# A change to a kernel

A Trainium2 kernel in raw Bass. Each change is traced through the code before it is run; then its result is given, and at the end why.

## The inputs

From the reference program:

~~~python
kernel_name = 'mk_gnn_preln_d2_gnn_r8_71c7cb'
~~~

The reference program's inputs, by name, type and shape:

~~~text
x: float32 [1024, 512]
src: int32 [16384]
dst: int32 [16384]
L0_gnn_Wq: float32 [512, 512]
L0_gnn_bq: float32 [512]
L0_gnn_Wk: float32 [512, 512]
L0_gnn_bk: float32 [512]
L0_gnn_Wv: float32 [512, 512]
L0_gnn_bv: float32 [512]
L1_gnn_W1: float32 [512, 512]
L1_gnn_b1: float32 [512]
L1_gnn_gamma: float32 [512]
L1_gnn_beta: float32 [512]
L1_gnn_W2: float32 [512, 512]
L1_gnn_b2: float32 [512]
~~~

## The kernel

This version passes the check below. Parts that the changes do not touch are left out, as marked.

~~~python
from contextlib import ExitStack
import concourse.bass as bass
from concourse import mybir
P = 128
N = 1024
D = 512
E = 16384
NT = N // P
KC = D // P
NCH = E // P
HALF = 512
UNROLL = 4
RING = 4
BLOCKS = (7, 0, 1, 2, 3, 4, 5, 6)
QUOTAS = (3, 2, 2, 2, 2, 2, 2, 1)
TURNS = ((0, 1, 2, 3), (4, 5), (6, 7))
KV_BANKS = 3
STAGE_K = 2
EXACT = 4096.0
SCALE = float(D) ** -0.5
NEG = -1.0e6
EPS = 1e-5
ALU = mybir.AluOpType
ACT = mybir.ActivationFunctionType
AX = mybir.AxisListType
# ... lines 26 to 32 left out
def gnn_kernel(nc, x, src, dst, Wq, bq, Wk, bk, Wv, bv, W1, b1, gamma, beta, W2, b2, out):
    ctx = ExitStack()
    def sb(name, shape, dt, where=ctx):
        return where.enter_context(nc.sbuf_tensor(name, shape, dt))
    def shared(*groups):
        made = []
        for g in groups:
            s = ExitStack()
            made += [sb(name, shape, dt, s) for name, shape, dt in g]
            s.close()
        return made
    def hold(name, kib):
        sb(name, [P, 256 * kib], F32)
    hT, pT, w2, g32 = shared(
        [("hT", [P, 2, KC, N], F32R)],
        [("pT", [P, 2, 2, NT, P], F32R), ("w2", [P, 2, KC, D], F32R)],
        [("g32", [P, KC, N], F32)])
    hold("region_hT", 32)
    wA, x1 = shared([("wA", [P, 2, KC, D], F32R)], [("x1", [P, NT, D], F32)])
    hold("region_wA", 16)
    wB = sb("wB", [P, 2, KC, D], F32R)
    qh, src_oh, edge_i, edge_f = shared(
        [("qh", [P, NT, 2, KC * P], F32R)],
        [("src_oh", [P, RING, UNROLL, N], BF16)],
        [("edge_i", [P, 2, P], I32), ("edge_f", [P, 2, P], F32)])
    hold("region_qh", 32)
    kT, cnt = shared([("kT", [P, 2, KC, N], F32R)], [("cnt", [P, NT, N], F32R)])
    hold("region_kT", 32)
    v, zT = shared([("v", [P, NT, 2, D], F32R)], [("zT", [P, 2, KC, N], F32R)])
    hold("region_v", 32)
    T = sb("T", [P, 2, N], F32)
    stage = sb("stage", [P, STAGE_K, D], F32)
    cnt16 = sb("cnt16", [P, NT, N], I16)
    adj = sb("adj", [P, NT, N], U8)
    xt = sb("xt", [P, 2, D], F32)
    ht, iota = shared([("ht", [P, D], F32)], [("iota", [P, N], F16)])
    hold("region_ht", 2)
    dst_oh = sb("dst_oh", [P, RING, UNROLL, P], BF16)
    ecol = sb("ecol", [P, 2, NCH], F32)
    hnT, res, res_h, adjT = shared([("hnT", [P, 2, KC * P], F32R)],
                             [("res", [P, HALF], F32R), ("res_h", [P, 2, P], F32R)],
# ... lines 74 to 91 left out
    lsum = sb("lsum", [P, 4, NT], F32)
    lnc = sb("lnc", [P, 6, NT], F32)
    deg = sb("deg", [P, NT], F32)
    dinv = sb("dinv", [P, NT], F32)
    degm = sb("degm", [P, 4], F32)
    flag = sb("flag", [1, 1], I32)
    smx = sb("smx", [P, 4, NT], F32)
    bnst = sb("bnst", [P, 2, 6], F32)
    bnag = sb("bnag", [P, NT, 2], F32)
    bnc = sb("bnc", [P, 4, KC], F32)
    lnb = sb("lnb", [P, 4, NT], F32)
    ps = ctx.enter_context(nc.psum_tensor("ps", [P, 8, HALF], F32))
    bank = lambda b: ps[:, b, :]
    sem_names = """ident_ready iota_ready consts item_raw item_biased item_hi item_lo cnt_act cnt_dve edges_in x_in0 x_in1 w_in stage_hi stage_lo bcol_in bias_in b1_in
    edge_f_ready ecol_ps ecol_ready span_ready span_max bounds_ready onehots onehots_used c_done c16
    adjT_ready adj_ps adj_evac  dinv_ready ln_sum ln_mean ln_sq ln_coef h_ready hT_ps hT_hi hT_lo
    kv_ps q_ps q_hi q_lo s_ps mask_set masked top_ready exp_done rinv_ready pT_ps p_hi p_lo
    pv_ps x1_ready bn_ready ln2_coef h2_ready h2T_ps h2T_hi h2T_lo w1_ps h1_tmp h1_hi h1_lo
    diag_ready bc_ps bc_ready cnt_ready agg1_ps g_ready gstat z_coef z_ready z_hi z_lo w2_ps h2b_tmp h2b_hi h2b_lo
    agg2_ps out_ready out_done0 out_done1 small pool_small flag_max flag_ready res_ready res_used vb_small""".split()
    S = {n: ctx.enter_context(nc.semaphore(n)) for n in sem_names}
    kv = [("k", n, c) if what == "k" else ("v", KC * n + c, 0) for n in range(2) for what in "kv" for c in range(KC)]
    behind = [kv[sum(QUOTAS[:i]):sum(QUOTAS[:i + 1])] for i in range(NT)]
    kv_bank = lambda item: 5 + kv.index(item) % KV_BANKS
    EARLY = len(TURNS[0])
    items = []
# ... lines 118 to 122 left out
    adj_bank = lambda i: 4 - i % 2
    def item_dest(item, part):
        what, n, c = item
        if what == "h":
            return hT[:, part, :, n * P:(n + 1) * P]
        return kT[:, part, c, n * HALF:(n + 1) * HALF] if what == "k" else v[:, n, part, :]
    weights = [(Wk, wA), (Wv, wB), (Wq, wA), (W1, wB), (W2, w2)]
    LOADS = KC // STAGE_K
    ACT_COUNTS, DVE_COUNTS = (0, 1, 2, 3), (4, 5, 6, 7)
    SPLIT_Q = next(i for i in range(NT) if kv[-KC - 1] in behind[i])
    block = ctx.enter_context(nc.Block())
    @block.sync
    def _(sp):
        sp.dma_start(edge_i[:, 0, :], dst.rearrange("(c j) -> c j", j=P)).then_inc(S["edges_in"], 16)
        sp.dma_start(edge_i[:, 1, :], src.rearrange("(c j) -> c j", j=P)).then_inc(S["edges_in"], 16)
        def load_x(n):
            if 2 <= n < NT + 2:
                sp.wait_ge(S["h_ready"], n - 1)
            if n >= NT + 2:
                sp.wait_ge(S["x1_ready"], n - NT - 1)
            sp.dma_start(xt[:, n % 2, :], x[(n % NT) * P:(n % NT + 1) * P, :]).then_inc(S[f"x_in{n % 2}"], 16)
        def load_w(i):
            w, _ = weights[i]
            for j in range(LOADS):
                n = i * LOADS + j
                if n:
                    sp.wait_ge(S["stage_hi"], n)
                    sp.wait_ge(S["stage_lo"], n)
                sp.dma_start(stage[:, :, :], w.rearrange("(k p) n -> p k n", p=P)[
                    :, j * STAGE_K:(j + 1) * STAGE_K, :]).then_inc(S["w_in"], 16)
        load_x(0)
        load_x(1)
        for i, b in enumerate((bq, bk, gamma, beta)):
            sp.dma_start(bcol[:, i, :], b.rearrange("(c p) -> p c", p=P),
                         allow_slow_non_contiguous=True).then_inc(S["bcol_in"], 16)
        sp.dma_start(bias_row[:, 0, :], bv.rearrange("(o n) -> o n", o=1).to_broadcast([P, D])).then_inc(S["bias_in"], 16)
        sp.dma_start(bias_row[:, 1, :], b1.rearrange("(o n) -> o n", o=1).to_broadcast([P, D])).then_inc(S["b1_in"], 16)
        for t in range(2, NT):
            load_x(t)
            if t == 3:
                load_w(0)
                load_w(1)
        load_w(2)
        for t in range(2):
            load_x(NT + t)
        load_w(3)
        sp.wait_ge(S["item_biased"], NT)
        sp.dma_start(bias_row[:, 0, :], b2.rearrange("(o n) -> o n", o=1).to_broadcast([P, D])).then_inc(S["bias_in"], 16)
        for t in range(2, NT):
            load_x(NT + t)
            if t == 3:
                load_w(4)
        for t in range(NT):
            sp.wait_ge(S["out_ready"], t + 1)
            sp.dma_start(out[t * P:(t + 1) * P, :], xt[:, t % 2, :]).then_inc(S[f"out_done{t % 2}"], 16)
        for u in range(2):
            sp.wait_ge(S[f"out_done{u}"], 16 * NT // 2)
    @block.gpsimd
    def _(pool):
        def pw(out_, in_, w):
            return pool.tensor_tensor(out_, in_, half_pow[:, 0:w], ALU.pow)
        pool.memset(ident[:, :], 0.0).then_inc(S["small"], 1)
        pool.iota(blk0[:, :], pattern=[[P, NT]], base=0, channel_multiplier=0,
                  allow_small_or_imprecise_dtypes=True)
        pool.iota(chunk1[:, 0:1], pattern=[[0, 1]], base=1, channel_multiplier=1,
                  allow_small_or_imprecise_dtypes=True)
        pool.iota(chunk1[:, 1:2], pattern=[[0, 1]], base=NCH, channel_multiplier=-1,
                  allow_small_or_imprecise_dtypes=True).then_inc(S["iota_ready"], 1)
        pool.wait_ge(S["small"], 1)
        pool.affine_select(out=ident[:, :], in_=ident[:, :], compare_op=ALU.not_equal, fill=1.0, base=0,
                           pattern=[[-1, P]], channel_multiplier=1).then_inc(S["ident_ready"], 1)
        pool.iota(iota[:, :], pattern=[[1, N]], base=0, channel_multiplier=0,
                  allow_small_or_imprecise_dtypes=True).then_inc(S["iota_ready"], 1)
        pool.memset(zerob[:, :], 0.0)
        pool.memset(half_pow[:, :], -0.5).then_inc(S["consts"], 1)
        pool.wait_ge(S["span_ready"], 1)
        pool.partition_all_reduce(spanr[:, :, :].rearrange("p a b -> p (a b)"),
                                  span[:, :, :].rearrange("p a b -> p (a b)"), P,
                                  bass.bass_isa.ReduceOp.max).then_inc(S["span_max"], 1)
        pool.wait_ge(S["ident_ready"], 1)
        pool.tensor_copy(identb[:, :], ident[:, :])
        pool.memset(ones[:, :], 1.0).then_inc(S["consts"], 1)
        n_small = [0]
        def step(ins):
            n_small[0] += 1
            ins.then_inc(S["pool_small"], 1)
            pool.wait_ge(S["pool_small"], n_small[0])
        def ln1_mean(t):
            pool.wait_ge(S["ln_sum"], t + 1)
            pool.tensor_scalar(lnc[:, 0, t:t + 1], lsum[:, 0, t:t + 1], -1.0 / D, 0.0, ALU.mult,
                               ALU.add).then_inc(S["ln_mean"], 1)
        def ln1_coef(t):
            pool.wait_ge(S["ln_sq"], t + 1)
            step(pool.tensor_scalar(lnc[:, 1, t:t + 1], lsum[:, 1, t:t + 1], 1.0 / D, EPS, ALU.mult, ALU.add))
            step(pw(lnc[:, 2, t:t + 1], lnc[:, 1, t:t + 1], 1))
            pool.tensor_tensor(lnc[:, 3, t:t + 1], lnc[:, 0, t:t + 1], lnc[:, 2, t:t + 1],
                               ALU.mult).then_inc(S["ln_coef"], 1)
        def split_w(i):
            _, w = weights[i]
            for j in range(LOADS):
                n = i * LOADS + j
                ks = slice(j * STAGE_K, (j + 1) * STAGE_K)
                pool.wait_ge(S["stage_hi"], n + 1)
                pool.tensor_tensor(w[:, 1, ks, :], stage[:, :, :], w[:, 0, ks, :].bitcast(F32),
                                   ALU.subtract).then_inc(S["stage_lo"], 1)
        def split_item(item):
            i = nth(item)
            buf = vb[:, i % 2, :]
            if item[0] == "v":
                pool.wait_ge(S["item_raw"], i)
                pool.tensor_tensor(buf, buf, bias_row[:, 0, :], ALU.add).then_inc(S["item_biased"], 1)
            pool.wait_ge(S["item_hi"], i)
            if item[0] == "h":
                buf = buf.rearrange("p (k n) -> p k n", k=KC)
            pool.tensor_tensor(item_dest(item, 1), buf, item_dest(item, 0).bitcast(F32),
                               ALU.subtract).then_inc(S["item_lo"], 1)
        for t in TURNS[0]:
            ln1_mean(t)
            ln1_coef(t)
        split_w(0)
        split_w(1)
        pool.wait_ge(S["bias_in"], 16)
        for i in range(NT):
            if 0 < i < len(TURNS):
# ... lines 247 to 260 left out
        def mask_fill(t):
            if t >= 2:
                pool.wait_ge(S["pT_ps"], t - 1)
            pool.memset(T[:, t % 2, :], NEG / SCALE).then_inc(S["mask_set"], 1)
        def ln2_coef(t):
            pool.wait_ge(S["bn_ready"], t + 1)
            step(pool.tensor_scalar(lnb[:, 0, t:t + 1], bnag[:, t, 1:2], 1.0, EPS, ALU.mult, ALU.add))
            step(pw(lnb[:, 1, t:t + 1], lnb[:, 0, t:t + 1], 1))
            step(pool.tensor_scalar(lnb[:, 2, t:t + 1], bnag[:, t, 0:1], -1.0, 0.0, ALU.mult, ALU.add))
            pool.tensor_tensor(lnb[:, 3, t:t + 1], lnb[:, 2, t:t + 1], lnb[:, 1, t:t + 1],
                               ALU.mult).then_inc(S["ln2_coef"], 1)
# ... lines 272 to 280 left out
        for c in range(KC):
# ... lines 282 to 284 left out
            if c == 0:
                pool.wait_ge(S["bcol_in"], 64)
            step(pool.tensor_tensor(bnc[:, 2, c:c + 1], bnc[:, 1, c:c + 1], bcol[:, 2, c:c + 1], ALU.mult))
            step(pool.tensor_tensor(bnc[:, 0, c:c + 1], bnag[:, c, 0:1], bnc[:, 2, c:c + 1], ALU.mult))
            pool.tensor_tensor(bnc[:, 3, c:c + 1], bcol[:, 3, c:c + 1], bnc[:, 0, c:c + 1],
                               ALU.subtract).then_inc(S["z_coef"], 1)
    @block.scalar
    def _(act):
        def split_w(i):
            _, w = weights[i]
            for j in range(LOADS):
                n = i * LOADS + j
                act.wait_ge(S["w_in"], 16 * (n + 1))
                act.activation(w[:, 0, j * STAGE_K:(j + 1) * STAGE_K, :], stage[:, :, :],
                               ACT.Copy).then_inc(S["stage_hi"], 1)
        def hT_hi(t):
            act.wait_ge(S["hT_ps"], t + 1)
            act.activation(hT[:, 0, :, t * P:(t + 1) * P], bank(turn_bank(t)).rearrange("p (k n) -> p k n", k=KC),
                           ACT.Copy).then_inc(S["hT_hi"], 1)
        def adj_out(i):
            act.wait_ge(S["adj_ps"], i + 1)
            act.activation(adj[:, :, BLOCKS[i] * P:(BLOCKS[i] + 1) * P],
                           bank(adj_bank(i)).bitcast(BF16).rearrange("p (s n) -> p s n", s=NT),
                           ACT.Copy).then_inc(S["adj_evac"], 1)
        def layer_norm(t):
            h = T[:, (t % KC) // 2, (t % 2) * D:(t % 2 + 1) * D]
            act.wait_ge(S[f"x_in{t % 2}"], 16 * (t // 2 + 1))
            if t >= KC:
                act.wait_ge(S["hT_ps"], t - KC + 1)
            act.activation(h, xt[:, t % 2, :], ACT.Copy, accum_out=lsum[:, 0, t:t + 1]).then_inc(S["ln_sum"], 1)
            act.wait_ge(S["ln_mean"], t + 1)
            act.activation(h, xt[:, t % 2, :], ACT.Square, bias=lnc[:, 0, t:t + 1],
                           accum_out=lsum[:, 1, t:t + 1]).then_inc(S["ln_sq"], 1)
            act.wait_ge(S["ln_coef"], t + 1)
            act.activation(h, xt[:, t % 2, :], ACT.Relu, bias=lnc[:, 3, t:t + 1],
                           scale=lnc[:, 2, t:t + 1]).then_inc(S["h_ready"], 1)
        def counts(i):
            b = BLOCKS[i]
            act.wait_ge(S["c_done"], i + 1)
            act.activation(cnt16[:, b, :], ps[:, 0:2, :].rearrange("p a n -> p (a n)"), ACT.Copy,
                           accum_out=deg[:, b:b + 1]).then_inc(S["c16"], 1)
        def hi_of(item):
            i = nth(item)
            act.wait_ge(*((S["item_biased"], item[1] + 1) if item[0] == "v" else (S["item_raw"], i)))
            buf = vb[:, i % 2, :]
            if item[0] == "h":
                buf = buf.rearrange("p (k n) -> p k n", k=KC)
            act.activation(item_dest(item, 0), buf, ACT.Copy).then_inc(S["item_hi"], 1)
        late = []
        def take(item):
            what, n, c = item
            i = nth(item)
            act.wait_ge(S["hT_ps"], n + 1) if what == "h" else act.wait_ge(S["kv_ps"], kv.index(item) + 1)
            if i > 2:
                act.wait_ge(S["item_lo"], i - 2)
            if what == "k":
                ins = act.activation(vb[:, i % 2, :], bank(kv_bank(item)), ACT.Identity, bias=bcol[:, 1, c:c + 1])
            else:
                ins = act.activation(vb[:, i % 2, :], bank(turn_bank(n) if what == "h" else kv_bank(item)), ACT.Copy)
            ins.then_inc(S["item_raw"], 1)
            while late:
                hi_of(late.pop())
            if what == "v":
                late.append(item)
            else:
                hi_of(item)
        for t in TURNS[0]:
            layer_norm(t)
        split_w(0)
        split_w(1)
        act.wait_ge(S["bcol_in"], 64)
        for i in range(NT):
            if i < len(TURNS):
                for t in TURNS[i]:
                    hT_hi(t) if t < EARLY else take(("h", t, 0))
            counts(i)
            if i + 1 < len(TURNS):
                for t in TURNS[i + 1]:
                    layer_norm(t)
            if i >= 2:
                adj_out(i - 2)
            for item in behind[i]:
                take(item)
# ... lines 368 to 373 left out
        def q_hi(g):
            n, c = divmod(g, KC)
            act.wait_ge(S["q_ps"], g + 1)
            act.activation(qh[:, 4 * n:4 * n + 4, 0, c * P:(c + 1) * P], bank(q_bank(g)), ACT.Identity,
                           bias=bcol[:, 0, c:c + 1]).then_inc(S["q_hi"], 1)
        for g in range(KC):
            q_hi(g)
        def softmax_exp(t):
            act.wait_ge(S["top_ready"], t + 1)
            act.activation(T[:, t % 2, :], T[:, t % 2, :], ACT.Exp, bias=smx[:, 1, t:t + 1], scale=SCALE,
                           accum_out=smx[:, 2, t:t + 1]).then_inc(S["exp_done"], 1)
        def p_hi(t):
            act.wait_ge(S["pT_ps"], t + 1)
            if t >= 2:
                act.wait_ge(S["pv_ps"], t - 1)
            act.activation(pT[:, t % 2, 0, :, :], ps[:, 4:6, :].rearrange("p a (k n) -> p (a k) n", n=P),
                           ACT.Copy).then_inc(S["p_hi"], 1)
        def h2_relu(t):
            act.wait_ge(S["ln2_coef"], t + 1)
            if t >= 1:
                act.wait_ge(S["h2T_ps"], t)
            act.activation(ht[:, :], x1[:, t, :], ACT.Relu, bias=lnb[:, 3, t:t + 1],
                           scale=lnb[:, 1, t:t + 1]).then_inc(S["h2_ready"], 1)
        def h2T_hi(t):
            act.wait_ge(S["h2T_ps"], t + 1)
            if t >= 1:
                act.wait_ge(S["w1_ps"], t)
            act.activation(hnT[:, 0, :], bank(7), ACT.Copy).then_inc(S["h2T_hi"], 1)
        def h1_hi(t):
            act.wait_ge(S["h1_tmp"], t + 1)
            act.activation(qh[:, t, 0, :], vb[:, t % 2, :], ACT.Copy, scale=dinv[:, t:t + 1]).then_inc(S["h1_hi"], 1)
        def count_parts(blocks):
            for b in blocks:
                act.activation(cnt[:, b, :], cnt16[:, b, :], ACT.Copy).then_inc(S["cnt_act"], 1)
        act.wait_ge(S["dinv_ready"], 1)
        for i in range(NT + 2):
# ... lines 410 to 417 left out
            if i == 0:
                q_hi(KC)
                q_hi(KC + 1)
            if i < NT:
                softmax_exp(i)
            if i == 0:
                act.wait_ge(S["kv_ps"], len(kv))
                split_w(3)
            if i == 3:
                act.wait_ge(S["q_ps"], 2 * KC)
                split_w(4)
            if i >= 2:
                h1_hi(i - 2)
            if i == NT - 1:
                act.wait_ge(S["s_ps"], NT)
                count_parts(ACT_COUNTS)
        act.wait_ge(S["bc_ps"], 1)
        act.activation(T[:, 1, :], ps[:, 4:6, :].rearrange("p a n -> p (a n)"), ACT.Copy).then_inc(S["bc_ready"], 1)
        for c in range(KC):
            act.wait_ge(S["z_coef"], c + 1)
            act.activation(g32[:, c, :], g32[:, c, :], ACT.Relu, bias=bnc[:, 3, c:c + 1],
                           scale=bnc[:, 2, c:c + 1]).then_inc(S["z_ready"], 1)
            act.wait_ge(S["z_ready"], c + 1)
            act.activation(zT[:, 0, c, :], g32[:, c, :], ACT.Copy).then_inc(S["z_hi"], 1)
        for t in range(NT):
            act.wait_ge(S["h2b_tmp"], t + 1)
            act.activation(qh[:, t, 0, :], vb[:, t % 2, :], ACT.Copy, scale=dinv[:, t:t + 1]).then_inc(S["h2b_hi"], 1)
    @block.vector
    def _(dve):
        n_small = [0]
        def step(ins):
            n_small[0] += 1
            ins.then_inc(S["vb_small"], 1)
            dve.wait_ge(S["vb_small"], n_small[0])
        dve.wait_ge(S["edges_in"], 32)
        dve.tensor_copy(edge_f[:, :, :], edge_i[:, :, :]).then_inc(S["edge_f_ready"], 1)
        dve.wait_ge(S["edge_f_ready"], 1)
# ... lines 455 to 472 left out
        def adj_cols(i):
            b = BLOCKS[i]
            dve.wait_ge(S["c16"], i + 1)
            if i >= 2:
                dve.wait_ge(S["adj_ps"], i - 1)
            dve.tensor_scalar(adjT[:, i % 2, :], cnt16[:, b, :], 1.0, None, ALU.min).then_inc(S["adjT_ready"], 1)
            dve.wait_ge(S["adjT_ready"], i + 1)
            dve.tensor_tensor(cnt16[:, b, b * P:(b + 1) * P], cnt16[:, b, b * P:(b + 1) * P], identb[:, :], ALU.add)
        def hT_lo(t):
            dve.wait_ge(S["hT_hi"], t + 1)
            dve.tensor_tensor(hT[:, 1, :, t * P:(t + 1) * P],
                              bank(turn_bank(t)).rearrange("p (k n) -> p k n", k=KC),
                              hT[:, 0, :, t * P:(t + 1) * P].bitcast(F32), ALU.subtract).then_inc(S["hT_lo"], 1)
# ... lines 486 to 514 left out
        dve.tensor_reduce(degm[:, 1:2], deg[:, :], AX.X, ALU.max).then_inc(S["flag_max"], 1)
# ... lines 516 to 518 left out
        dve.tensor_copy(flag[0:1, 0:1], degm[0:1, 3:4]).then_inc(S["flag_ready"], 1)
        def q_lo(g):
            n, c = divmod(g, KC)
            at = lambda part: qh[:, 4 * n:4 * n + 4, part, c * P:(c + 1) * P]
            dve.wait_ge(S["q_hi"], g + 1)
            dve.scalar_tensor_tensor(out=at(1), in0=bank(q_bank(g)).rearrange("p (t n) -> p t n", t=4),
                                     scalar=bcol[:, 0, c:c + 1], in1=at(0).bitcast(F32), op0=ALU.add,
                                     op1=ALU.subtract).then_inc(S["q_lo"], 1)
        dve.wait_ge(S["bcol_in"], 64)
        for g in range(KC):
            q_lo(g)
        def mask_and_max(t):
            dve.wait_ge(S["mask_set"], t + 1)
            dve.wait_ge(S["s_ps"], t + 1)
            dve.copy_predicated(T[:, t % 2, :], adj[:, t, :],
                                ps[:, 2 * (t % 2):2 * (t % 2) + 2, :].rearrange("p a n -> p (a n)")
                                ).then_inc(S["masked"], 1)
            dve.wait_ge(S["masked"], t + 1)
            step(dve.tensor_reduce(smx[:, 0, t:t + 1], T[:, t % 2, :], AX.X, ALU.max))
            dve.tensor_scalar(smx[:, 1, t:t + 1], smx[:, 0, t:t + 1], -SCALE, None, ALU.mult).then_inc(S["top_ready"], 1)
        def p_lo(t):
            dve.wait_ge(S["p_hi"], t + 1)
            dve.tensor_tensor(pT[:, t % 2, 1, :, :], ps[:, 4:6, :].rearrange("p a (k n) -> p (a k) n", n=P),
                              pT[:, t % 2, 0, :, :].bitcast(F32), ALU.subtract).then_inc(S["p_lo"], 1)
            dve.wait_ge(S["exp_done"], t + 1)
            dve.reciprocal(smx[:, 3, t:t + 1], smx[:, 2, t:t + 1]).then_inc(S["rinv_ready"], 1)
        def residual(t):
            n = NT + t
            dve.wait_ge(S[f"x_in{n % 2}"], 16 * (n // 2 + 1))
            dve.wait_ge(S["rinv_ready"], t + 1)
            dve.wait_ge(S["pv_ps"], t + 1)
            dve.scalar_tensor_tensor(out=x1[:, t, :], in0=bank(6), scalar=smx[:, 3, t:t + 1], in1=xt[:, n % 2, :],
                                     op0=ALU.mult, op1=ALU.add).then_inc(S["x1_ready"], 1)
            dve.wait_ge(S["x1_ready"], t + 1)
            step(dve.bn_stats(bnst[:, 0, :], x1[:, t, :]))
            dve.bn_aggr(bnag[:, t, :], bnst[:, 0:1, :]).then_inc(S["bn_ready"], 1)
            dve.wait_ge(S["bn_ready"], t + 1)
        def h2T_lo(t):
            dve.wait_ge(S["h2T_hi"], t + 1)
            dve.tensor_tensor(hnT[:, 1, :], bank(7), hnT[:, 0, :].bitcast(F32), ALU.subtract).then_inc(S["h2T_lo"], 1)
        def h1_out(t):
            dve.wait_ge(S["w1_ps"], t + 1)
            dve.tensor_tensor(vb[:, t % 2, :], bank(7), bias_row[:, 1, :], ALU.add).then_inc(S["h1_tmp"], 1)
            dve.wait_ge(S["h1_hi"], t + 1)
            dve.scalar_tensor_tensor(out=qh[:, t, 1, :], in0=vb[:, t % 2, :], scalar=dinv[:, t:t + 1],
                                     in1=qh[:, t, 0, :].bitcast(F32), op0=ALU.mult,
                                     op1=ALU.subtract).then_inc(S["h1_lo"], 1)
        dve.wait_ge(S["b1_in"], 16)
        for i in range(NT + 2):
            if i >= 2:
# ... lines 569 to 583 left out
                    dve.tensor_copy(cnt[:, b, :], cnt16[:, b, :]).then_inc(S["cnt_dve"], 1)
# ... lines 585 to 590 left out
        def z_lo(c):
            dve.wait_ge(S["z_hi"], c + 1)
            dve.tensor_tensor(zT[:, 1, c, :], g32[:, c, :], zT[:, 0, c, :].bitcast(F32),
                              ALU.subtract).then_inc(S["z_lo"], 1)
        dve.wait_ge(S["flag_ready"], 1)
        large = dve.value_load(flag[0:1, 0:1], min_val=0, max_val=1)
        def rest_of_counts(g, cols, h_cols=None):
            with dve.If(large > 0):
                with dve.Fori(0, NT) as d:
                    dve.wait_ge(S["res_used"], d + g * NT + 1)
                    w = cols.stop - cols.start
                    if h_cols:
                        dve.tensor_copy(res_h[:, :, :], qh[:, bass.ds(d, 1), :, h_cols].rearrange(
                            "p t a n -> p (t a) n").bitcast(F32))
                    dve.tensor_tensor(res[:, 0:w], cnt16[:, bass.ds(d, 1), cols].rearrange("p t n -> p (t n)"),
                                      cnt[:, bass.ds(d, 1), cols].rearrange("p t n -> p (t n)").bitcast(F32),
                                      ALU.subtract).then_inc(S["res_ready"], 1)
        dve.wait_ge(S["cnt_act"], len(ACT_COUNTS))
        dve.wait_ge(S["bc_ready"], 1)
        for c in range(KC):
            for n in range(2):
# ... lines 612 to 614 left out
                dve.tensor_tensor(g32[:, c, n * HALF:(n + 1) * HALF], bank(g),
                                  T[:, 1, n * HALF:(n + 1) * HALF], ALU.mult).then_inc(S["g_ready"], 1)
                dve.wait_ge(S["g_ready"], g + 1)
                step(dve.bn_stats(bnst[:, n, :], g32[:, c, n * HALF:(n + 1) * HALF]))
            dve.bn_aggr(bnag[:, c, :], bnst[:, :, :]).then_inc(S["gstat"], 1)
# ... lines 620 to 622 left out
        z_lo(KC - 1)
        dve.wait_ge(S["bias_in"], 32)
        for t in range(NT):
            dve.wait_ge(S["w2_ps"], t + 1)
            dve.tensor_tensor(vb[:, t % 2, :], bank(t), bias_row[:, 0, :], ALU.add).then_inc(S["h2b_tmp"], 1)
            dve.wait_ge(S["h2b_hi"], t + 1)
            dve.scalar_tensor_tensor(out=qh[:, t, 1, :], in0=vb[:, t % 2, :], scalar=dinv[:, t:t + 1],
                                     in1=qh[:, t, 0, :].bitcast(F32), op0=ALU.mult,
                                     op1=ALU.subtract).then_inc(S["h2b_lo"], 1)
        for t in range(NT):
            rest_of_counts(2 * KC + t, slice(t * P, (t + 1) * P))
            dve.wait_ge(S["agg2_ps"], t + 1)
            if t >= 2:
                dve.wait_ge(S[f"out_done{t % 2}"], 16 * (t // 2))
            dve.scalar_tensor_tensor(out=xt[:, t % 2, :], in0=bank(t), scalar=dinv[:, t:t + 1],
                                     in1=x1[:, t, :], op0=ALU.mult, op1=ALU.add).then_inc(S["out_ready"], 1)
    @block.tensor
    def _(pe):
        def three(out_, stat, mov, first, last):
            pe.matmul(out_, stat(1), mov(0), start=first, stop=False)
            pe.matmul(out_, stat(0), mov(1), start=False, stop=False)
            return pe.matmul(out_, stat(0), mov(0), start=False, stop=last)
        pe.wait_ge(S["ident_ready"], 1)
        pe.wait_ge(S["edge_f_ready"], 1)
        for i in range(2):
            m = pe.transpose(bank(6)[:, i * P:(i + 1) * P], edge_f[:, i, :], ident[:, :])
        m.then_inc(S["ecol_ps"], 1)
        def hT_turn(t):
            pe.wait_ge(S["h_ready"], t + 1)
            if t == EARLY:
                pe.wait_ge(S["hT_lo"], EARLY)
            if t >= EARLY + 2:
                pe.wait_ge(S["item_raw"], nth(("h", t - 2, 0)))
            for k in range(KC):
                m = pe.transpose(bank(turn_bank(t))[:, k * P:(k + 1) * P],
                                 T[:, (t % KC) // 2, (t % 2) * D + k * P:(t % 2) * D + (k + 1) * P], ident[:, :])
            m.then_inc(S["hT_ps"], 1)
        def adj_turn(i):
            pe.wait_ge(S["adjT_ready"], i + 1)
            if i == 1:
                pe.wait_ge(S["item_raw"], nth(("h", NT - 1, 0)))
            if i >= 2:
                pe.wait_ge(S["adj_evac"], i - 1)
            for s in range(NT):
                m = pe.transpose(bank(adj_bank(i)).bitcast(BF16)[:, s * P:(s + 1) * P],
                                 adjT[:, i % 2, s * P:(s + 1) * P], identb[:, :])
            m.then_inc(S["adj_ps"], 1)
        pe.wait_ge(S["ecol_ready"], 1)
        pe.wait_ge(S["bounds_ready"], 1)
        pe.wait_ge(S["consts"], 2)
        pe.sem_inc(S["onehots_used"], RING)
        used = pe.alloc_register("used")
        pe.reg_mov(used, 0)
        def kv_product(item):
            what, n, c = item
            g = kv.index(item)
            if g == 0:
                pe.wait_ge(S["hT_lo"], EARLY)
                pe.wait_ge(S["stage_lo"], LOADS)
            if item == ("v", 0, 0):
                pe.wait_ge(S["stage_lo"], 2 * LOADS)
            if item == ("k", 1, 0):
                pe.wait_ge(S["item_lo"], nth(("h", NT - 1, 0)))
            if g >= KV_BANKS:
                pe.wait_ge(S["item_raw"], nth(kv[g - KV_BANKS]))
            for k in range(KC):
                if what == "k":
                    m = three(bank(kv_bank(item)), lambda a: wA[:, a, k, c * P:(c + 1) * P],
                              lambda a: hT[:, a, k, n * HALF:(n + 1) * HALF], k == 0, k == KC - 1)
                else:
                    m = three(bank(kv_bank(item)), lambda a: hT[:, a, k, n * P:(n + 1) * P],
                              lambda a: wB[:, a, k, :], k == 0, k == KC - 1)
            m.then_inc(S["kv_ps"], 1)
        for i, b in enumerate(BLOCKS):
            if i >= 1:
# ... lines 698 to 723 left out
                kv_product(item)
        adj_turn(NT - 2)
        adj_turn(NT - 1)
        def q_product(g):
            n, c = divmod(g, KC)
            if g == 0:
                pe.wait_ge(S["stage_lo"], 3 * LOADS)
                pe.wait_ge(S["adj_evac"], NT - 1)
                pe.wait_ge(S["item_raw"], len(items))
            if g >= KC:
                pe.wait_ge(S["q_lo"], {0: 3, 1: 4, 2: 5, 3: 6}[g - KC])
            for k in range(KC):
                m = three(bank(q_bank(g)), lambda a: wA[:, a, k, c * P:(c + 1) * P],
                          lambda a: hT[:, a, k, n * HALF:(n + 1) * HALF], k == 0, k == KC - 1)
            m.then_inc(S["q_ps"], 1)
        for g in range(KC):
            q_product(g)
        def scores(t):
            if t == 0:
                pe.wait_ge(S["q_lo"], KC)
                pe.wait_ge(S["c16"], NT)
                pe.wait_ge(S["item_lo"], len(items))
            if t == 4:
                pe.wait_ge(S["q_lo"], 2 * KC)
# ... lines 748 to 754 left out
        def p_turn(t):
            pe.wait_ge(S["exp_done"], t + 1)
            if t == 0:
                pe.wait_ge(S["q_lo"], 2)
            if t >= 1:
                pe.wait_ge(S["p_lo"], t)
            for k in range(NT):
                m = pe.transpose(ps[:, 4 + k // 4, (k % 4) * P:(k % 4 + 1) * P], T[:, t % 2, k * P:(k + 1) * P],
                                 ident[:, :])
            m.then_inc(S["pT_ps"], 1)
        def weighted_v(t):
            pe.wait_ge(S["p_lo"], t + 1)
            if t == 0:
                pe.wait_ge(S["q_lo"], 2 * KC)
            if t >= 1:
                pe.wait_ge(S["x1_ready"], t)
            for k in range(NT):
                m = three(bank(6), lambda a: pT[:, t % 2, a, k, :], lambda a: v[:, k, a, :], k == 0, k == NT - 1)
            m.then_inc(S["pv_ps"], 1)
        def h2_turn(t):
            pe.wait_ge(S["h2_ready"], t + 1)
            if t >= 1:
                pe.wait_ge(S["h1_tmp"], t)
            for k in range(KC):
                m = pe.transpose(bank(7)[:, k * P:(k + 1) * P], ht[:, k * P:(k + 1) * P], ident[:, :])
            m.then_inc(S["h2T_ps"], 1)
        def times_w1(t):
            pe.wait_ge(S["h2T_lo"], t + 1)
            if t == 0:
                pe.wait_ge(S["stage_lo"], 4 * LOADS)
            for k in range(KC):
                m = three(bank(7), lambda a: hnT[:, a, k * P:(k + 1) * P], lambda a: wB[:, a, k, :],
                          k == 0, k == KC - 1)
            m.then_inc(S["w1_ps"], 1)
        pe.wait_ge(S["flag_ready"], 1)
        large = pe.value_load(flag[0:1, 0:1], min_val=0, max_val=1)
        pe.sem_inc(S["res_used"], 1)
        def rest_of_counts(g, product):
            with pe.If(large > 0):
                with pe.Fori(0, NT) as d:
                    pe.wait_ge(S["res_ready"], d + g * NT + 1)
                    product(1, d)
                    product(0, d).then_inc(S["res_used"], 1)
        def agg1(groups, ds):
            for g in groups:
                c, n = divmod(g, 2)
                for d in ds:
                    if g == 0:
                        pe.wait_ge(S["h1_lo"], d + 1)
                        if d in ACT_COUNTS:
                            pe.wait_ge(S["cnt_act"], ACT_COUNTS.index(d) + 1)
                        else:
                            pe.wait_ge(S["cnt_dve"], DVE_COUNTS.index(d) + 1)
                    for a in (1, 0):
                        last = d == NT - 1 and a == 0
                        if last:
                            rest_of_counts(g, lambda a, d: pe.matmul(bank(g), res_h[:, a, :], res[:, :], start=False,
                                                                     stop=False, skip_group_check=True))
                        m = pe.matmul(bank(g), qh[:, d, a, c * P:(c + 1) * P],
                                      cnt[:, d, n * HALF:(n + 1) * HALF], start=(d == 0 and a == 1), stop=last)
                if NT - 1 in ds:
                    m.then_inc(S["agg1_ps"], 1)
# ... lines 817 to 848 left out
        pe.wait_ge(S["bc_ready"], 1)
        agg1((4, 5), range(0, NT - 1))
        agg1((0, 1, 2, 3, 4, 5), range(NT - 1, NT))
        pe.wait_ge(S["h1_tmp"], NT)
        agg1((6, 7), range(0, NT))
        def times_w2(t, ks):
            for k in ks:
                m = three(bank(t), lambda a: zT[:, a, k, t * P:(t + 1) * P], lambda a: w2[:, a, k, :],
                          k == 0, k == KC - 1)
            if KC - 1 in ks:
                m.then_inc(S["w2_ps"], 1)
        pe.wait_ge(S["stage_lo"], 5 * LOADS)
        pe.wait_ge(S["z_lo"], KC - 1)
        for t in range(6):
            times_w2(t, range(KC - 1))
        pe.wait_ge(S["z_lo"], KC)
        for t in range(6):
            times_w2(t, (KC - 1,))
        for t in range(6, NT):
            times_w2(t, range(KC))
        def agg2(t, ds):
            for d in ds:
                if t == 0:
                    pe.wait_ge(S["h2b_lo"], d + 1)
                for a in (1, 0):
                    last = d == NT - 1 and a == 0
                    if last:
                        rest_of_counts(2 * KC + t, lambda a, d: pe.matmul(
                            bank(t), res[:, 0:P], qh[:, bass.ds(d, 1), a, :].rearrange("p t n -> p (t n)"),
                            start=False, stop=False, skip_group_check=True))
                    m = pe.matmul(bank(t), cnt[:, d, t * P:(t + 1) * P], qh[:, d, a, :],
                                  start=(d == 0 and a == 1), stop=last)
            if NT - 1 in ds:
                m.then_inc(S["agg2_ps"], 1)
        pe.wait_ge(S["h2b_tmp"], 4)
        for d in range(NT):
# ... lines 885 to 889 left out
_INS = ["x", "src", "dst", "L0_gnn_Wq", "L0_gnn_bq", "L0_gnn_Wk", "L0_gnn_bk", "L0_gnn_Wv", "L0_gnn_bv",
        "L1_gnn_W1", "L1_gnn_b1", "L1_gnn_gamma", "L1_gnn_beta", "L1_gnn_W2", "L1_gnn_b2"]
def kernel(**inputs):
# ... lines 893 to 897 left out
    for name in _INS:
        a = np.ascontiguousarray(inputs[name])
        arrays[name + "_in"] = a
        args.append(nc.dram_tensor(name + "_in", a.shape, mybir.dt.from_np(a.dtype), kind="ExternalInput").ap())
    args.append(nc.dram_tensor("out_0", (N, D), F32, kind="ExternalOutput").ap())
# ... lines 903 to 906 left out
~~~

## The check

Each version is built for the chip and then run in the instruction-level simulator with its race detector on. The run must end, and the outputs must be finite and agree with the reference within bounds. A version can fail by a data race, a semaphore race, a deadlock, NaN or inf, wrong values, a read of memory that it has not written, or a refusal by the build. The simulator fills memory that was never written with NaN and refuses most reads of bytes that still belong to an earlier tile.

## Change 1, to the kernel above

~~~diff
--- before.py
+++ after.py
@@ -15,7 +15,8 @@
 QUOTAS = (3, 2, 2, 2, 2, 2, 2, 1)
 TURNS = ((0, 1, 2, 3), (4, 5), (6, 7))
 KV_BANKS = 3
-STAGE_K = 2
+LOADS = 2
+XT = 4
 EXACT = 4096.0
 SCALE = float(D) ** -0.5
 NEG = -1.0e6
@@ -43,14 +44,18 @@
         return made
     def hold(name, kib):
         sb(name, [P, 256 * kib], F32)
-    hT, pT, w2, g32 = shared(
+    hT, pT, w2, pT_, w2_raw, g32 = shared(
         [("hT", [P, 2, KC, N], F32R)],
         [("pT", [P, 2, 2, NT, P], F32R), ("w2", [P, 2, KC, D], F32R)],
+        [("pT_", [P, 2, 2, NT, P], F32R), ("w2_raw", [P, 2, KC, D], F32)],
         [("g32", [P, KC, N], F32)])
     hold("region_hT", 32)
-    wA, x1 = shared([("wA", [P, 2, KC, D], F32R)], [("x1", [P, NT, D], F32)])
+    wA, wA_raw, x1 = shared([("wA", [P, 2, KC, D], F32R)],
+                            [("wA_raw", [P, 2, KC, D], F32)],
+                            [("x1", [P, NT, D], F32)])
     hold("region_wA", 16)
-    wB = sb("wB", [P, 2, KC, D], F32R)
+    wB, wB_raw = shared([("wB", [P, 2, KC, D], F32R)], [("wB_raw", [P, 2, KC, D], F32)])
+    hold("region_wB", 16)
     qh, src_oh, edge_i, edge_f = shared(
         [("qh", [P, NT, 2, KC * P], F32R)],
         [("src_oh", [P, RING, UNROLL, N], BF16)],
@@ -61,10 +66,9 @@
     v, zT = shared([("v", [P, NT, 2, D], F32R)], [("zT", [P, 2, KC, N], F32R)])
     hold("region_v", 32)
     T = sb("T", [P, 2, N], F32)
-    stage = sb("stage", [P, STAGE_K, D], F32)
     cnt16 = sb("cnt16", [P, NT, N], I16)
     adj = sb("adj", [P, NT, N], U8)
-    xt = sb("xt", [P, 2, D], F32)
+    xt = sb("xt", [P, XT, D], F32)
     ht, iota = shared([("ht", [P, D], F32)], [("iota", [P, N], F16)])
     hold("region_ht", 2)
     dst_oh = sb("dst_oh", [P, RING, UNROLL, P], BF16)
@@ -102,13 +106,13 @@
     lnb = sb("lnb", [P, 4, NT], F32)
     ps = ctx.enter_context(nc.psum_tensor("ps", [P, 8, HALF], F32))
     bank = lambda b: ps[:, b, :]
-    sem_names = """ident_ready iota_ready consts item_raw item_biased item_hi item_lo cnt_act cnt_dve edges_in x_in0 x_in1 w_in stage_hi stage_lo bcol_in bias_in b1_in
+    sem_names = """ident_ready iota_ready consts item_raw item_biased item_hi item_lo cnt_act cnt_dve edges_in x_in0 x_in1 x_in2 x_in3 wA_in0 wA_in1 wB_in0 wB_in1 w2_in0 w2_in1 w_hi w_lo bcol_in bias_in b1_in
     edge_f_ready ecol_ps ecol_ready span_ready span_max bounds_ready onehots onehots_used c_done c16
     adjT_ready adj_ps adj_evac  dinv_ready ln_sum ln_mean ln_sq ln_coef h_ready hT_ps hT_hi hT_lo
     kv_ps q_ps q_hi q_lo s_ps mask_set masked top_ready exp_done rinv_ready pT_ps p_hi p_lo
     pv_ps x1_ready bn_ready ln2_coef h2_ready h2T_ps h2T_hi h2T_lo w1_ps h1_tmp h1_hi h1_lo
     diag_ready bc_ps bc_ready cnt_ready agg1_ps g_ready gstat z_coef z_ready z_hi z_lo w2_ps h2b_tmp h2b_hi h2b_lo
-    agg2_ps out_ready out_done0 out_done1 small pool_small flag_max flag_ready res_ready res_used vb_small""".split()
+    agg2_ps out_ready out_done0 out_done1 out_done2 out_done3 small pool_small flag_max flag_ready res_ready res_used vb_small""".split()
     S = {n: ctx.enter_context(nc.semaphore(n)) for n in sem_names}
     kv = [("k", n, c) if what == "k" else ("v", KC * n + c, 0) for n in range(2) for what in "kv" for c in range(KC)]
     behind = [kv[sum(QUOTAS[:i]):sum(QUOTAS[:i + 1])] for i in range(NT)]
@@ -126,8 +130,13 @@
         if what == "h":
             return hT[:, part, :, n * P:(n + 1) * P]
         return kT[:, part, c, n * HALF:(n + 1) * HALF] if what == "k" else v[:, n, part, :]
-    weights = [(Wk, wA), (Wv, wB), (Wq, wA), (W1, wB), (W2, w2)]
-    LOADS = KC // STAGE_K
+    weights = [(Wk, wA, wA_raw, "wA_in", 16), (Wv, wB, wB_raw, "wB_in", 16), (Wq, wA, wA_raw, "wA_in", 32),
+               (W1, wB, wB_raw, "wB_in", 32), (W2, w2, w2_raw, "w2_in", 16)]
+    def weight_load(i, j, what):
+        k = KC // LOADS
+        w, raw = weights[i][1:3]
+        at, part = {"hi": (w, 0), "lo": (w, 1), "raw": (raw, 1)}[what]
+        return at[:, part, j * k:(j + 1) * k, :]
     ACT_COUNTS, DVE_COUNTS = (0, 1, 2, 3), (4, 5, 6, 7)
     SPLIT_Q = next(i for i in range(NT) if kv[-KC - 1] in behind[i])
     block = ctx.enter_context(nc.Block())
@@ -136,47 +145,44 @@
         sp.dma_start(edge_i[:, 0, :], dst.rearrange("(c j) -> c j", j=P)).then_inc(S["edges_in"], 16)
         sp.dma_start(edge_i[:, 1, :], src.rearrange("(c j) -> c j", j=P)).then_inc(S["edges_in"], 16)
         def load_x(n):
-            if 2 <= n < NT + 2:
-                sp.wait_ge(S["h_ready"], n - 1)
-            if n >= NT + 2:
-                sp.wait_ge(S["x1_ready"], n - NT - 1)
-            sp.dma_start(xt[:, n % 2, :], x[(n % NT) * P:(n % NT + 1) * P, :]).then_inc(S[f"x_in{n % 2}"], 16)
+            if XT <= n < NT + XT:
+                sp.wait_ge(S["h_ready"], n - XT + 1)
+            if n >= NT + XT:
+                sp.wait_ge(S["x1_ready"], n - NT - XT + 1)
+            sp.dma_start(xt[:, n % XT, :], x[(n % NT) * P:(n % NT + 1) * P, :]).then_inc(S[f"x_in{n % XT}"], 16)
         def load_w(i):
-            w, _ = weights[i]
+            k = KC // LOADS
             for j in range(LOADS):
-                n = i * LOADS + j
-                if n:
-                    sp.wait_ge(S["stage_hi"], n)
-                    sp.wait_ge(S["stage_lo"], n)
-                sp.dma_start(stage[:, :, :], w.rearrange("(k p) n -> p k n", p=P)[
-                    :, j * STAGE_K:(j + 1) * STAGE_K, :]).then_inc(S["w_in"], 16)
-        load_x(0)
-        load_x(1)
+                sp.dma_start(weight_load(i, j, "raw"), weights[i][0].rearrange("(k p) n -> p k n", p=P)[
+                    :, j * k:(j + 1) * k, :]).then_inc(S[f"{weights[i][3]}{j}"], 16)
+        for t in range(XT):
+            load_x(t)
+        load_w(0)
         for i, b in enumerate((bq, bk, gamma, beta)):
             sp.dma_start(bcol[:, i, :], b.rearrange("(c p) -> p c", p=P),
                          allow_slow_non_contiguous=True).then_inc(S["bcol_in"], 16)
+        load_w(1)
         sp.dma_start(bias_row[:, 0, :], bv.rearrange("(o n) -> o n", o=1).to_broadcast([P, D])).then_inc(S["bias_in"], 16)
         sp.dma_start(bias_row[:, 1, :], b1.rearrange("(o n) -> o n", o=1).to_broadcast([P, D])).then_inc(S["b1_in"], 16)
-        for t in range(2, NT):
+        for t in range(XT, NT):
             load_x(t)
-            if t == 3:
-                load_w(0)
-                load_w(1)
+        for t in range(XT):
+            load_x(NT + t)
+        sp.wait_ge(S["kv_ps"], kv.index(("k", 1, KC - 1)) + 1)
         load_w(2)
-        for t in range(2):
-            load_x(NT + t)
+        sp.wait_ge(S["kv_ps"], len(kv))
         load_w(3)
         sp.wait_ge(S["item_biased"], NT)
         sp.dma_start(bias_row[:, 0, :], b2.rearrange("(o n) -> o n", o=1).to_broadcast([P, D])).then_inc(S["bias_in"], 16)
-        for t in range(2, NT):
+        sp.wait_ge(S["q_ps"], 2 * KC)
+        load_w(4)
+        for t in range(XT, NT):
             load_x(NT + t)
-            if t == 3:
-                load_w(4)
         for t in range(NT):
             sp.wait_ge(S["out_ready"], t + 1)
-            sp.dma_start(out[t * P:(t + 1) * P, :], xt[:, t % 2, :]).then_inc(S[f"out_done{t % 2}"], 16)
-        for u in range(2):
-            sp.wait_ge(S[f"out_done{u}"], 16 * NT // 2)
+            sp.dma_start(out[t * P:(t + 1) * P, :], xt[:, t % XT, :]).then_inc(S[f"out_done{t % XT}"], 16)
+        for u in range(XT):
+            sp.wait_ge(S[f"out_done{u}"], 16 * NT // XT)
     @block.gpsimd
     def _(pool):
         def pw(out_, in_, w):
@@ -218,13 +224,10 @@
             pool.tensor_tensor(lnc[:, 3, t:t + 1], lnc[:, 0, t:t + 1], lnc[:, 2, t:t + 1],
                                ALU.mult).then_inc(S["ln_coef"], 1)
         def split_w(i):
-            _, w = weights[i]
             for j in range(LOADS):
-                n = i * LOADS + j
-                ks = slice(j * STAGE_K, (j + 1) * STAGE_K)
-                pool.wait_ge(S["stage_hi"], n + 1)
-                pool.tensor_tensor(w[:, 1, ks, :], stage[:, :, :], w[:, 0, ks, :].bitcast(F32),
-                                   ALU.subtract).then_inc(S["stage_lo"], 1)
+                pool.wait_ge(S["w_hi"], i * LOADS + j + 1)
+                pool.tensor_tensor(weight_load(i, j, "lo"), weight_load(i, j, "raw"), weight_load(i, j, "hi").bitcast(F32),
+                                   ALU.subtract).then_inc(S["w_lo"], 1)
         def split_item(item):
             i = nth(item)
             buf = vb[:, i % 2, :]
@@ -291,12 +294,10 @@
     @block.scalar
     def _(act):
         def split_w(i):
-            _, w = weights[i]
             for j in range(LOADS):
-                n = i * LOADS + j
-                act.wait_ge(S["w_in"], 16 * (n + 1))
-                act.activation(w[:, 0, j * STAGE_K:(j + 1) * STAGE_K, :], stage[:, :, :],
-                               ACT.Copy).then_inc(S["stage_hi"], 1)
+                act.wait_ge(S[f"{weights[i][3]}{j}"], weights[i][4])
+                act.activation(weight_load(i, j, "hi"), weight_load(i, j, "raw"),
+                               ACT.Copy).then_inc(S["w_hi"], 1)
         def hT_hi(t):
             act.wait_ge(S["hT_ps"], t + 1)
             act.activation(hT[:, 0, :, t * P:(t + 1) * P], bank(turn_bank(t)).rearrange("p (k n) -> p k n", k=KC),
@@ -308,15 +309,15 @@
                            ACT.Copy).then_inc(S["adj_evac"], 1)
         def layer_norm(t):
             h = T[:, (t % KC) // 2, (t % 2) * D:(t % 2 + 1) * D]
-            act.wait_ge(S[f"x_in{t % 2}"], 16 * (t // 2 + 1))
+            act.wait_ge(S[f"x_in{t % XT}"], 16 * (t // XT + 1))
             if t >= KC:
                 act.wait_ge(S["hT_ps"], t - KC + 1)
-            act.activation(h, xt[:, t % 2, :], ACT.Copy, accum_out=lsum[:, 0, t:t + 1]).then_inc(S["ln_sum"], 1)
+            act.activation(h, xt[:, t % XT, :], ACT.Copy, accum_out=lsum[:, 0, t:t + 1]).then_inc(S["ln_sum"], 1)
             act.wait_ge(S["ln_mean"], t + 1)
-            act.activation(h, xt[:, t % 2, :], ACT.Square, bias=lnc[:, 0, t:t + 1],
+            act.activation(h, xt[:, t % XT, :], ACT.Square, bias=lnc[:, 0, t:t + 1],
                            accum_out=lsum[:, 1, t:t + 1]).then_inc(S["ln_sq"], 1)
             act.wait_ge(S["ln_coef"], t + 1)
-            act.activation(h, xt[:, t % 2, :], ACT.Relu, bias=lnc[:, 3, t:t + 1],
+            act.activation(h, xt[:, t % XT, :], ACT.Relu, bias=lnc[:, 3, t:t + 1],
                            scale=lnc[:, 2, t:t + 1]).then_inc(S["h_ready"], 1)
         def counts(i):
             b = BLOCKS[i]
@@ -351,13 +352,14 @@
         for t in TURNS[0]:
             layer_norm(t)
         split_w(0)
-        split_w(1)
         act.wait_ge(S["bcol_in"], 64)
         for i in range(NT):
             if i < len(TURNS):
                 for t in TURNS[i]:
                     hT_hi(t) if t < EARLY else take(("h", t, 0))
             counts(i)
+            if i == 0:
+                split_w(1)
             if i + 1 < len(TURNS):
                 for t in TURNS[i + 1]:
                     layer_norm(t)
@@ -421,10 +423,8 @@
             if i < NT:
                 softmax_exp(i)
             if i == 0:
-                act.wait_ge(S["kv_ps"], len(kv))
                 split_w(3)
             if i == 3:
-                act.wait_ge(S["q_ps"], 2 * KC)
                 split_w(4)
             if i >= 2:
                 h1_hi(i - 2)
@@ -544,10 +544,10 @@
             dve.reciprocal(smx[:, 3, t:t + 1], smx[:, 2, t:t + 1]).then_inc(S["rinv_ready"], 1)
         def residual(t):
             n = NT + t
-            dve.wait_ge(S[f"x_in{n % 2}"], 16 * (n // 2 + 1))
+            dve.wait_ge(S[f"x_in{n % XT}"], 16 * (n // XT + 1))
             dve.wait_ge(S["rinv_ready"], t + 1)
             dve.wait_ge(S["pv_ps"], t + 1)
-            dve.scalar_tensor_tensor(out=x1[:, t, :], in0=bank(6), scalar=smx[:, 3, t:t + 1], in1=xt[:, n % 2, :],
+            dve.scalar_tensor_tensor(out=x1[:, t, :], in0=bank(6), scalar=smx[:, 3, t:t + 1], in1=xt[:, n % XT, :],
                                      op0=ALU.mult, op1=ALU.add).then_inc(S["x1_ready"], 1)
             dve.wait_ge(S["x1_ready"], t + 1)
             step(dve.bn_stats(bnst[:, 0, :], x1[:, t, :]))
@@ -632,9 +632,9 @@
         for t in range(NT):
             rest_of_counts(2 * KC + t, slice(t * P, (t + 1) * P))
             dve.wait_ge(S["agg2_ps"], t + 1)
-            if t >= 2:
-                dve.wait_ge(S[f"out_done{t % 2}"], 16 * (t // 2))
-            dve.scalar_tensor_tensor(out=xt[:, t % 2, :], in0=bank(t), scalar=dinv[:, t:t + 1],
+            if t >= XT:
+                dve.wait_ge(S[f"out_done{t % XT}"], 16 * (t // XT))
+            dve.scalar_tensor_tensor(out=xt[:, t % XT, :], in0=bank(t), scalar=dinv[:, t:t + 1],
                                      in1=x1[:, t, :], op0=ALU.mult, op1=ALU.add).then_inc(S["out_ready"], 1)
     @block.tensor
     def _(pe):
@@ -678,9 +678,9 @@
             g = kv.index(item)
             if g == 0:
                 pe.wait_ge(S["hT_lo"], EARLY)
-                pe.wait_ge(S["stage_lo"], LOADS)
+                pe.wait_ge(S["w_lo"], LOADS)
             if item == ("v", 0, 0):
-                pe.wait_ge(S["stage_lo"], 2 * LOADS)
+                pe.wait_ge(S["w_lo"], 2 * LOADS)
             if item == ("k", 1, 0):
                 pe.wait_ge(S["item_lo"], nth(("h", NT - 1, 0)))
             if g >= KV_BANKS:
@@ -727,7 +727,7 @@
         def q_product(g):
             n, c = divmod(g, KC)
             if g == 0:
-                pe.wait_ge(S["stage_lo"], 3 * LOADS)
+                pe.wait_ge(S["w_lo"], 3 * LOADS)
                 pe.wait_ge(S["adj_evac"], NT - 1)
                 pe.wait_ge(S["item_raw"], len(items))
             if g >= KC:
@@ -781,7 +781,7 @@
         def times_w1(t):
             pe.wait_ge(S["h2T_lo"], t + 1)
             if t == 0:
-                pe.wait_ge(S["stage_lo"], 4 * LOADS)
+                pe.wait_ge(S["w_lo"], 4 * LOADS)
             for k in range(KC):
                 m = three(bank(7), lambda a: hnT[:, a, k * P:(k + 1) * P], lambda a: wB[:, a, k, :],
                           k == 0, k == KC - 1)
@@ -852,20 +852,24 @@
         pe.wait_ge(S["h1_tmp"], NT)
         agg1((6, 7), range(0, NT))
         def times_w2(t, ks):
+            if 0 in ks:
+                pe.wait_ge(S["g_ready"], t + 1)
             for k in ks:
                 m = three(bank(t), lambda a: zT[:, a, k, t * P:(t + 1) * P], lambda a: w2[:, a, k, :],
                           k == 0, k == KC - 1)
             if KC - 1 in ks:
                 m.then_inc(S["w2_ps"], 1)
-        pe.wait_ge(S["stage_lo"], 5 * LOADS)
-        pe.wait_ge(S["z_lo"], KC - 1)
-        for t in range(6):
-            times_w2(t, range(KC - 1))
-        pe.wait_ge(S["z_lo"], KC)
-        for t in range(6):
-            times_w2(t, (KC - 1,))
+        pe.wait_ge(S["w_lo"], 5 * LOADS)
+        for k in range(2):
+            pe.wait_ge(S["z_lo"], k + 1)
+            for t in range(6):
+                times_w2(t, (k,))
         for t in range(6, NT):
-            times_w2(t, range(KC))
+            times_w2(t, (0, 1))
+        for k in range(2, KC):
+            pe.wait_ge(S["z_lo"], k + 1)
+            for t in range(NT):
+                times_w2(t, (k,))
         def agg2(t, ds):
             for d in ds:
                 if t == 0:
~~~

### Trace

1. Inventory, in diff order.
- Constants: `STAGE_K` goes; `LOADS = 2` and `XT = 4` arrive.
- SBUF: `pT_`, `w2_raw`, `wA_raw`, `wB_raw` are F32 views over the old regions; `hold("region_wB", 16)` is added; `stage` is gone; `xt` grows to 4 slots.
- Semaphores: `w_in`, `stage_hi` and `stage_lo` give way to six per-half load semaphores, `w_hi` and `w_lo`; `x_in2`, `x_in3`, `out_done2` and `out_done3` are added.
- `weights` and `weight_load`: "raw" is part 1 of the F32 view, the same bytes as "lo".
- SP: x loads run four deep; weight loads go into the final buffers behind `kv_ps` and `q_ps` waits; output slots are taken modulo 4.
- Pool and Act `split_w`: new operands and waits.
- Act: `split_w(1)` moves behind `counts(0)`; two waits are removed before `split_w(3)` and `split_w(4)`.
- DVE: `xt` indices change in `residual` and the output loop.
- PE: `stage_lo` becomes `w_lo`; `times_w2` waits on `g_ready` and runs k outermost.

2. Space and layout. `stage` took 2·512·4 = 4096 bytes; two more `xt` slots take 2·2048 = 4096 bytes. The net is zero. `wB` is 2·4·512·4 = 16 KiB, equal to its hold. In `region_hT`, `pT_` takes 2·2·8·128·4 = 16 KiB, so `w2_raw` starts at 16 KiB, exactly as `w2` does. `wA_raw` and `wA` agree as well. Twelve semaphores come and three go; the listed names stay well under the 256 that the Trainium skill's overview gives.

3. Operands of the split. Does the DMA cast? `raw` is F32, like the weights, so the SP load is plain; the Trainium skill's DMA page ties casts to GpSimd. Act reads raw (part 1) and writes hi (part 0). Pool then writes lo over raw, element for element at the same addresses, with hi bitcast to F32. Pool touches no PSUM here. The last writer of each byte that PE reads as F32R writes through the F32R view. Act's read precedes Pool's overwrite through `pool.wait_ge(S["w_hi"], i * LOADS + j + 1)`.

4. First weight loads. Loads 0 and 1 go to untouched `wA` and `wB`. `wA_in0` and `wA_in1` reach 16 each, one DMA per semaphore, and Act waits for 16. Load 2 brings 32. Could load 2's increments help meet the 16? SP waits for `kv_ps` of 12 first, which needs products of load 0, so Act passed 16 long before.

5. Reuse of `wA`. kv order is k0–3, v0–3, k(1,0–3), v4–7, so `kv.index(("k", 1, 3))` is 11 and SP waits for 12. That is the last K product, so no reader of `wA` remains when load 2 writes part 1. Act's part 0 write follows `wA_in` at 32. Load 3 into `wB` waits for `kv_ps` 16, past every V product. The removed Act wait on `len(kv)` is therefore carried by the DMA's semaphore.

6. Reuse of the hT region. Load 4 writes bytes 24–32 KiB, lying in part 1 of `hT`. SP waits for `q_ps` at 8, all Q products; these are the last readers, and the hT writers were needed for them. Act's hi write into 16–24 KiB follows `w2_in` at 16. `g32` occupies 0–16 KiB, clear of w2. The second removed wait is also covered.

7. Moved `split_w(1)`: is there a cycle? Act's `counts(0)` waits for `c_done` 1. PE's early K products need `w_lo` 2, from `split_w(0)` only; `v` item index 4 lies in `behind[1]`, after quota 3. Pool now sits at `w_hi` 3 and 4 until `counts(0)` ends. The printed Pool work that feeds the one-hots (iota, span reduction) precedes this. DVE's one-hot lines are partly left out, as is Pool's loop body; nothing printed shows block 0 needing Pool after `split_w(1)`. The next `layer_norm(4)` needs Pool, which has been released by then.

8. SP order as a hang risk. `load_x(4..7)` needs `h_ready` 1 to 4; `load_x(8..11)` needs 5 to 8, reached after Act's i = 1. SP then needs `kv_ps` 12. The `split_w(2)` call is in left-out Act lines; `SPLIT_Q` is 5, since the quota sums are 3, 5, 7, 9, 11, 13, and that iteration's printed takes include kv 11, which already requires `kv_ps` 12. Load 3 comes before the `item_biased` wait. At Act's i = 3, `split_w(4)` needs `q_ps` 8, the same condition that Act formerly waited on. `load_x(12)` follows, before `residual(4)`; residuals 0 to 3 have n = 8 to 11 already loaded.

9. `xt` counts. n = 0 gives slot 0 at 16; n = 9 gives slot 1 at 48; n = 15 gives slot 3 at 64. Load 4 waits for `h_ready` 1 (norm 0 finished its reads), 11 waits for 8, 12 for `x1_ready` 1, 15 for 4. Each refill follows the reader of its predecessor, so no two loads share a semaphore in flight. Output t = 4 waits for `out_done0` 16, t = 7 for `out_done3` 16; the final value is 16·8/4 = 32. DVE's residual reads all precede output writes, with `x1_ready` waited on.

10. `times_w2` banks. Can PE overwrite bank t before DVE has read its agg1 result? With k = 0 the call waits for `g_ready` t + 1, and DVE raises that after reading `bank(g)`. For t = 6 and 7, `(0, 1)` contains 0, so 7 and 8 are required. agg1 for groups 6 and 7 is issued earlier on PE, so DVE can reach them without w2 work. The Trainium skill's PSUM page says a starting matmul clears only its bank in the written quadrants; each t has its own bank, so eight open groups do not disturb each other.

11. `times_w2` operands. Slice k is read after `z_lo` k + 1; t = 6 and 7 use k = 0, 1 after `z_lo` 2. k = 2 and 3 each have their wait. `z_lo(c)` follows `z_hi`, so both halves are in place. `w_lo` 10 covers all w2 halves. At k = 3 the increments of `w2_ps` come in order t = 0 to 7, matching DVE's `t + 1`; DVE reads finished bank t while PE writes higher ones. `w2_ps` never rises before k = 3.

12. Weighing. The riskiest new access is load 4's DMA into the hT region, closed by `sp.wait_ge(S["q_ps"], 2 * KC)`; next is early reuse of the g banks, closed by the `g_ready` wait. The remaining doubt is Pool's left-out loop in step 7. The forecast is that the version passes.

Verdict before the run: it passes the check (chance of passing: 87 in 100).

### Result

The version passed the check.

## Why change 1 passed

A near version failed with a semaphore race:

~~~text
SemaphoreRace: Activation (I-431) waits for semaphore $114 w_in0 >= 16, which can be met by SP (I-58) (incremented it to 16) and also by SP (I-64) (incremented it to 32): on hardware the wait may pass after either.
~~~

From that version to this one:

~~~diff
--- before.py
+++ after.py
@@ -107,5 +107,5 @@
     ps = ctx.enter_context(nc.psum_tensor("ps", [P, 8, HALF], F32))
     bank = lambda b: ps[:, b, :]
-    sem_names = """ident_ready iota_ready consts item_raw item_biased item_hi item_lo cnt_act cnt_dve edges_in x_in0 x_in1 x_in2 x_in3 w_in0 w_in1 w_hi w_lo bcol_in bias_in b1_in
+    sem_names = """ident_ready iota_ready consts item_raw item_biased item_hi item_lo cnt_act cnt_dve edges_in x_in0 x_in1 x_in2 x_in3 wA_in0 wA_in1 wB_in0 wB_in1 w2_in0 w2_in1 w_hi w_lo bcol_in bias_in b1_in
     edge_f_ready ecol_ps ecol_ready span_ready span_max bounds_ready onehots onehots_used c_done c16
     adjT_ready adj_ps adj_evac  dinv_ready ln_sum ln_mean ln_sq ln_coef h_ready hT_ps hT_hi hT_lo
@@ -131,8 +131,9 @@
             return hT[:, part, :, n * P:(n + 1) * P]
         return kT[:, part, c, n * HALF:(n + 1) * HALF] if what == "k" else v[:, n, part, :]
-    weights = [(Wk, wA, wA_raw), (Wv, wB, wB_raw), (Wq, wA, wA_raw), (W1, wB, wB_raw), (W2, w2, w2_raw)]
+    weights = [(Wk, wA, wA_raw, "wA_in", 16), (Wv, wB, wB_raw, "wB_in", 16), (Wq, wA, wA_raw, "wA_in", 32),
+               (W1, wB, wB_raw, "wB_in", 32), (W2, w2, w2_raw, "w2_in", 16)]
     def weight_load(i, j, what):
         k = KC // LOADS
-        _, w, raw = weights[i]
+        w, raw = weights[i][1:3]
         at, part = {"hi": (w, 0), "lo": (w, 1), "raw": (raw, 1)}[what]
         return at[:, part, j * k:(j + 1) * k, :]
@@ -154,5 +155,5 @@
             for j in range(LOADS):
                 sp.dma_start(weight_load(i, j, "raw"), weights[i][0].rearrange("(k p) n -> p k n", p=P)[
-                    :, j * k:(j + 1) * k, :]).then_inc(S[f"w_in{j}"], 16)
+                    :, j * k:(j + 1) * k, :]).then_inc(S[f"{weights[i][3]}{j}"], 16)
         for t in range(XT):
             load_x(t)
@@ -295,5 +296,5 @@
         def split_w(i):
             for j in range(LOADS):
-                act.wait_ge(S[f"w_in{j}"], 16 * (i + 1))
+                act.wait_ge(S[f"{weights[i][3]}{j}"], weights[i][4])
                 act.activation(weight_load(i, j, "hi"), weight_load(i, j, "raw"),
                                ACT.Copy).then_inc(S["w_hi"], 1)
@@ -852,4 +853,6 @@
         agg1((6, 7), range(0, NT))
         def times_w2(t, ks):
+            if 0 in ks:
+                pe.wait_ge(S["g_ready"], t + 1)
             for k in ks:
                 m = three(bank(t), lambda a: zT[:, a, k, t * P:(t + 1) * P], lambda a: w2[:, a, k, :],
@@ -862,5 +865,4 @@
             for t in range(6):
                 times_w2(t, (k,))
-        pe.wait_ge(S["g_ready"], 2 * KC)
         for t in range(6, NT):
             times_w2(t, (0, 1))
~~~

The version holds because each half of each weight buffer has its own load semaphore. SP increments it with `.then_inc(S[f"{weights[i][3]}{j}"], 16)`, and Act waits with `act.wait_ge(S[f"{weights[i][3]}{j}"], weights[i][4])`. Loads 0 and 1 sit in the SP queue with no wait for each other. They now raise `wA_in` and `wB_in`, so only one DMA can meet each wait for 16. The second DMA on a semaphore, load 2 or 3, follows a `kv_ps` wait. That count needs products built from the first load, so Act's wait for 16 has passed.

In the near version all five loads shared `w_in0` and `w_in1`. The message names it: Act's wait for `w_in0 >= 16` "can be met by SP (I-58)" and also by SP (I-64). In that version SP issues one DMA on `w_in0` per load, in order, so the steps to 16 and 32 are the first halves of loads 0 and 1. The rule comes from the message. The Trainium skill's DMA page gives the chip's reason: engines finish independently, so two DMAs in flight on one semaphore can fill the count before the first has landed.

The near version also placed its `g_ready` wait only before tiles 6 and 7. Here each tile's k = 0 call waits for `g_ready` at t + 1; the message does not test that.

The trace in hindsight. The forecast was right. Step 4 decided it: "one DMA per semaphore, and Act waits for 16", with load 2 held behind `kv_ps` 12. Step 10 closes the bank reuse with `g_ready` t + 1.

Step 1 is false in listing `pT_` among the F32 views: the diff declares it `F32R`. It only spaces `w2_raw` to 16 KiB and its size is the same, so nothing later depends on the slip. Step 7's "`v` item index 4 lies in `behind[1]`, after quota 3" holds: quotas 3 and 2 give `behind[1]` the kv indices 3 and 4. Recounting gives 12 for `kv_ps`, 8 for `q_ps` and 32 for `out_done`.

Steps 7 and 8 leaned on left-out lines: Pool's loop body, DVE's one-hot code, the call of `split_w(2)`. The pass settles that no deadlock arises there in the simulator; it settles nothing about the chip.

To carry over. When DMA loads lose the waits that kept them one at a time, check for each semaphore with a wait that counts only the first DMA that no second DMA can be in flight before the wait on the first has passed or the increments which that wait counts have arrived.
